# A change to a kernel

A Trainium2 kernel in raw Bass. Each change is traced through the code before it is run; then its result is given, and at the end why.

## The inputs

From the reference program:

~~~python
kernel_name = 'mk_sandwich_d2_jaxref_r4_246f1c'
~~~

The reference program's inputs, by name, type and shape:

~~~text
L0_attn_x: float32 [8, 1024, 256]
L0_attn_W_dq: float32 [256, 64]
L0_attn_W_uq: float32 [64, 256]
L0_attn_W_dkv: float32 [256, 64]
L0_attn_W_uk: float32 [64, 256]
L0_attn_W_uv: float32 [64, 256]
L0_attn_W_o: float32 [256, 256]
L0_ffn_fast_b: float32 [16, 16]
L0_ffn_w_fc: float32 [1024, 256]
L0_ffn_w_proj: float32 [256, 1024]
L0_ffn_u: float32 [1024, 16]
L0_ffn_v: float32 [16, 256]
L0_ffn_gate: float32 []
L1_attn_Wq: float32 [256, 256]
L1_attn_Wk: float32 [256, 256]
L1_attn_Wv: float32 [256, 256]
L1_attn_Wo: float32 [256, 256]
L1_attn_gamma: float32 [16]
L1_attn_beta: float32 [16]
L1_ffn_weight: float32 [256, 256]
L1_ffn_ln_gamma: float32 [256]
L1_ffn_ln_beta: float32 [256]
~~~

## The kernel

This version passes the check below. Parts that the changes do not touch are left out, as marked.

~~~python
from contextlib import ExitStack
import concourse.bass as bass
from concourse import mybir
F32 = mybir.dt.float32
BF16 = mybir.dt.bfloat16
ALU = mybir.AluOpType
ACT = mybir.ActivationFunctionType
AX = mybir.AxisListType
P = 128
EPS = 1e-5
EPS_IN = 1e-3
NEG = -3.0e38
PARTS = 3
Q_STACK = (0, 0, 1, 0, 1, 2)
K_STACK = (0, 1, 0, 2, 1, 0)
STACK = 16 * len(Q_STACK)
class Sizes:
    def __init__(self, x, w_dq, w_fc):
        self.B, self.S, self.D = x.shape
# ... lines 20 to 23 left out
        self.DC = self.D // P
        self.HC = self.HID // P
        self.TILES = self.B * self.S // P
        self.G = 4
        self.GT = self.G * P
        self.HPU = 4
        self.UPB = self.H // self.HPU
# ... lines 31 to 51 left out
class Resident:
    def __init__(self, nc, ctx, z):
# ... lines 54 to 56 left out
        self.ident = sb("ident", [P, P])
# ... lines 58 to 63 left out
        self.w_uv = sb("w_uv", [P, z.D])
# ... lines 65 to 68 left out
        self.w_qkv = sb("w_qkv", [P, z.DC, 3 * z.D])
# ... lines 70 to 77 left out
        self.bank = [self.psum[:, i, :] for i in range(8)]
        self.alone = ctx.enter_context(nc.semaphore("alone"))
        self.qk_dram = nc.dram_tensor("qk_parts", [PARTS, 2, z.B * z.D, z.S], BF16, kind="Internal").ap()
        self.v_dram = nc.dram_tensor("values", [z.UNITS, z.S, P], F32, kind="Internal").ap()
# ... lines 82 to 84 left out
def sems(nc, *names):
    return [nc.alloc_semaphore(n) for n in names]
# ... lines 87 to 89 left out
def statistics(m, dve, tiles, raw, mv, raw_done, mv_ready, n):
    for t, tile in enumerate(tiles):
        last = dve.bn_stats(raw[:, t, :], tile)
    last.then_inc(raw_done, 1)
    wait_alone(dve, raw_done, n + 1, m.alone)
    for t in range(len(tiles)):
        last = dve.bn_aggr(mv[:, t, :], raw[:, t, :])
    last.then_inc(mv_ready, 1)
def deviation(act, mv, sd, eps, mv_ready, sd_ready, n, credit=0, scale=1.0):
    act.wait_ge(mv_ready, n + 1 + credit)
    act.activation(sd[:, :], mv[:, :, 1], ACT.Sqrt, bias=eps[:, 0:1], scale=scale).then_inc(sd_ready, 1)
def inverse(dve, sd, rs, sd_ready, rs_ready, n):
    dve.wait_ge(sd_ready, n + 1)
    dve.reciprocal(rs[:, :], sd[:, :]).then_inc(rs_ready, 1)
    dve.wait_ge(rs_ready, n + 1)
def normalise(dve, out, tiles, mv, rs):
    for t, tile in enumerate(tiles):
        last = dve.tensor_scalar(out[:, t, :], tile, mv[:, t, 0:1], rs[:, t:t + 1], ALU.subtract, ALU.mult)
    return last
def turn_group(pe, z, banks, src, ident):
    for c in range(z.DC):
        for t in range(z.G):
            last = pe.transpose(banks[c][:, t * P:(t + 1) * P], src[:, t, c * P:(c + 1) * P], ident[:, :])
    return last
def staggered(eng, groups, ahead, behind, behind_first=False):
    for u in range(2):
        ahead(0, u)
    with eng.Fori(0, groups // 2 - 1) as i:
        for u in range(2):
            if behind_first:
                behind(i, u)
            ahead(i + 1, u)
            if not behind_first:
                behind(i, u)
    for u in range(2):
        behind(groups // 2 - 1, u)
def three_stages(eng, groups, order):
    rounds = groups // 2
    def round_of(i, has_last, has_now, has_next):
        for u in range(2):
            order(lambda fn: fn(i - 1, u) if has_last else None, lambda fn: fn(i, u) if has_now else None,
                  lambda fn: fn(i + 1, u) if has_next else None)
    round_of(-1, False, False, True)
    round_of(0, False, True, True)
    with eng.Fori(1, rounds - 1) as i:
        round_of(i, True, True, True)
    round_of(rounds - 1, True, True, False)
    round_of(rounds, True, False, False)
def of_group(z, x, n):
    return [x[:, bass.ds(n * z.G + t, 1), :] for t in range(z.G)]
def weights_pass(nc, z, m, a):
    with ExitStack() as ctx:
# ... lines 142 to 165 left out
        (loaded, ident_zero, ident_ready, zeros_ready, step, pe_step, drained, total_ready, total_in) = sems(
# ... lines 167 to 192 left out
        def _(pool):
            pool.memset(m.ident[:, :], 0.0).then_inc(ident_zero, 1)
# ... lines 195 to 200 left out
            pool.partition_all_reduce(total[:, :], sums[:, z.HC + z.DC:], P,
                                      bass.bass_isa.ReduceOp.add).then_inc(total_ready, 1)
# ... lines 203 to 205 left out
        def _(dve):
# ... lines 207 to 227 left out
            for name, w, dst, rows, width, at in ((T_FC, fc, fc_w, z.HC, z.D, 0),
                                                  (T_PROJ, proj, proj_w, z.DC, z.HID, z.HC)):
                view = neg[:, :].rearrange("p (r w) -> p r w", r=rows)
                for r in range(rows):
                    k = at + r
# ... lines 233 to 259 left out
            for n, (c, k) in enumerate((c, k) for c in range(z.DC) for k in range(z.HID // 512)):
# ... lines 261 to 266 left out
            for w in range(4):
                dst = m.w_qkv[:, :, w * z.D:(w + 1) * z.D] if w < 3 else m.wo1[:, :, :]
                take("qkv", lambda: dve.tensor_copy(dst, m.bank[w][:, :].rearrange("p (c n) -> p c n", c=z.DC)))
            for c in range(z.DC):
                view = m.w_qkv[:, c, 0:2 * z.D].rearrange("p (h f) -> p h f", f=z.DK)
# ... lines 272 to 276 left out
        def _(pe):
            pe.wait_ge(loaded, 16 * len(loads))
            pe.wait_ge(ident_ready, 2)
            pe.transpose(m.bank[0][0:rank, 0:rank], fast[:, :], m.ident[0:rank, 0:rank]).then_inc(pe_step, 1)
            pe.wait_ge(drained, pe_done["fast_t"])
            pe.matmul(m.bank[1][0:rank, 0:z.D], fast_t[:, :], v[:, :], start=True, stop=True).then_inc(pe_step, 1)
            for k in range(2):
                for t in range(4):
                    last = pe.transpose(m.bank[2 + k][0:rank, t * P:(t + 1) * P], u[:, 4 * k + t, :], m.ident[:, :])
# ... lines 286 to 289 left out
            for c in range(z.DC):
                for k in range(z.HID // 512):
                    for t in range(4):
                        last = pe.transpose(m.bank[4][:, t * P:(t + 1) * P],
                                            fc_w[:, 4 * k + t, c * P:(c + 1) * P], m.ident[:, :])
# ... lines 295 to 299 left out
            for g in range(z.HC // 2):
                if g >= 2:
                    pe.wait_ge(drained, done + g - 1)
                for j in range(2):
                    for c in range(z.DC):
                        col = j * z.D + c * P
                        last = pe.transpose(m.bank[6 + g % 2][:, col:col + P],
                                            proj_w[:, c, (2 * g + j) * P:(2 * g + j + 1) * P], m.ident[:, :])
                last.then_inc(pe_step, 1)
            for w in range(4):
                src = qkv[:, w, :, :] if w < 3 else wo[:, :, :]
                for c in range(z.DC):
                    for o in range(z.DC):
                        col = c * z.D + o * P
                        last = pe.transpose(m.bank[w][:, col:col + P], src[:, o, c * P:(c + 1) * P], m.ident[:, :])
                last.then_inc(pe_step, 1)
def latent_pass(nc, z, m, a):
    G, DC, GROUPS = z.G, z.DC, z.TILES // z.G
    xg = a["L0_attn_x"].rearrange("b s d -> (b s) d").rearrange("(n p) d -> p n d", p=P)
    with ExitStack() as ctx:
        def sb(name, shape, dt=F32):
            return [ctx.enter_context(nc.sbuf_tensor(f"l_{name}{u}", shape, dt)) for u in range(2)]
        raw, mv, sd, rs = sb("raw", [P, G, 6]), sb("mv", [P, G, 2]), sb("sd", [P, G]), sb("rs", [P, G])
        xn, xt, ct = sb("xn", [P, G, z.D]), sb("xt", [P, DC, z.GT]), sb("ct", [P, z.GT])
        parts, rest = sb("parts", [P, PARTS, 4, z.GT], BF16), sb("rest", [P, 4, z.GT])
        vx = sb("vx", [P, G, z.H, 32])
        x_loaded = sems(nc, "l_x_loaded0", "l_x_loaded1")
        stored = sems(nc, "l_stored0", "l_stored1")
        (raw_done, mv_ready, sd_ready, rs_ready, xn_ready, turned, xt_ready, c_ready, ct_ready, qk_ready,
         high_done, rest_done, mid_done, low_done, v_ready, vx_ready, ones_ready) = sems(
# ... lines 330 to 333 left out
        T0, CB, QK0, VB = 0, 2, 3, 7
        STORED = 16 * (PARTS * 4 + G)
        @block.sync
        def _(sp):
            for u in range(2):
                sp.sem_inc(stored[u], STORED)
            def load(i, u):
                n = 2 * i + u
                sp.wait_ge(mv_ready, n + 1)
                sp.dma_start(m.x[:, bass.ts(n, G), :], xg[:, bass.ts(n, G), :]).then_inc(x_loaded[u], 16)
            def store(i, u):
                n = 2 * i + u
                sp.wait_ge(vx_ready, 2 * n + 3)
                for t in range(G):
                    at = u * z.GT + t * P
                    sp.dma_start(m.v_dram[bass.ts(i, z.UPB), at:at + P, :].rearrange("g p k -> p g k"),
                                 vx[u][:, t, :, :].rearrange("p (g h) k -> p g (h k)", g=z.UPB)).then_inc(stored[u], 16)
                sp.wait_ge(low_done, n + 3)
                store_parts(sp, z, m, parts[u], stored[u], i, u)
            staggered(sp, GROUPS, load, store)
            for u in range(2):
                sp.wait_ge(stored[u], STORED * (GROUPS // 2 + 1))
        @block.vector
        def _(dve):
            for u in range(2):
                last = dve.memset(vx[u][:, :, :, 16:32], 1.0)
            last.then_inc(ones_ready, 1)
            dve.sem_inc(mv_ready, 2)
            dve.sem_inc(rest_done, 4)
            def norm(i, u):
                n = 2 * i + u
                dve.wait_ge(x_loaded[u], 16 * i + 16)
                tiles = of_group(z, m.x, n)
                statistics(m, dve, tiles, raw[u], mv[u], raw_done, mv_ready, n)
                inverse(dve, sd[u], rs[u], sd_ready, rs_ready, n)
                dve.wait_ge(turned, n + 1)
                normalise(dve, xn[u], tiles, mv[u], rs[u]).then_inc(xn_ready, 1)
            def split(i, u):
                n = 2 * i + u
                dve.wait_ge(low_done, n + 1)
                for j in range(4):
                    dve.wait_ge(high_done, 4 * n + j + 1)
                    dve.tensor_tensor(rest[u][:, j, :], m.bank[QK0 + j][:, :], parts[u][:, 0, j, :],
# ... lines 377 to 383 stand in the diff
            with pool.Fori(0, GROUPS // 2) as i:
                for u in range(2):
                    n = 2 * i + u
                    for j in range(4):
                        wait_alone(pool, mid_done, 4 * n + j + 1, m.alone)
                        last = pool.tensor_tensor(parts[u][:, 2, j, :], rest[u][:, j, :], parts[u][:, 1, j, :],
                                                  ALU.subtract)
                    last.then_inc(low_done, 1)
        @block.scalar
        def _(act):
            act.sem_inc(xt_ready, 1)
            act.sem_inc(ct_ready, 1)
            act.sem_inc(vx_ready, 1)
            def root(i, u):
                deviation(act, mv[u], sd[u], m.eps, mv_ready, sd_ready, 2 * i + u, credit=2)
            def take_turned(i, u):
                n = 2 * i + u
                act.wait_ge(turned, n + 3)
                act.wait_ge(c_ready, n + 1)
# ... lines 403 to 413 stand in the diff
                    act.activation(parts[u][:, 0, j, :], m.bank[QK0 + j][:, :], ACT.Copy).then_inc(high_done, 1)
                act.wait_ge(ones_ready, 1)
                for k in range(2):
                    act.wait_ge(v_ready, 2 * n + k + 5)
                    act.activation(vx[u][:, 2 * k:2 * k + 2, :, 0:16],
                                   m.bank[VB][:, :].rearrange("p (t h d) -> p t h d", t=2, d=16),
                                   ACT.Copy).then_inc(vx_ready, 1)
            for u in range(2):
                root(0, u)
# ... lines 423 to 464 stand in the diff
            eng.dma_start(m.qk_dram[part, j // 2, bass.ds(i * z.D + (j % 2) * P, P), u * z.GT:(u + 1) * z.GT],
                          parts[:, part, j, :]).then_inc(stored, 16)
def attend_pass(nc, z, m, softmax):
    tag = "a" if softmax else "b"
    RING = 3
    HPU, ST, UNITS = z.HPU, z.ST, z.UNITS
    ROUNDS = (UNITS - 2) // RING
    assert UNITS == RING * ROUNDS + 2
    ROWS = STACK + 2 if softmax else STACK
    steps = [(h, kt) for h in range(2) for kt in range(4 * (h + 1))]
    STEPS = len(steps)
    DIAG = [s for s, (h, kt) in enumerate(steps) if kt >= 4 * h]
    AHEAD = 2
    PAIRS = 2 if softmax else 3
    SLOTS = 4
    chunks = [(hd, qt, h) for hd in range(HPU) for qt in range(ST) for h in range(1 + qt // 4)]
    CH = len(chunks)
    SRING = 3
    with ExitStack() as ctx:
        def sb(name, shape, dt=F32, n=1):
            return [ctx.enter_context(nc.sbuf_tensor(f"{tag}_{name}{u}", shape, dt)) for u in range(n)]
        def sm(*names):
            return sems(nc, *[f"{tag}_{x}" for x in names])
# ... lines 488 to 492 left out
        stored = sm("stored0", "stored1")
        st_ready, p_ready, masked, pv_done, o_taken = sm("st_ready", "p_ready", "masked", "pv_done", "o_taken")
        LOADED = 16 * (2 * len(Q_STACK) + 1)
        STORED = 16 * 2 * HPU
        PV, PR, OT, STK, DR = SLOTS, PAIRS, 1, SRING, 2
        if softmax:
# ... lines 499 to 502 left out
            split, = sb("split", [P, 2, HPU * ST], BF16)
            rows, = sb("rows", [P, 2, HPU * ST], BF16)
            rows_loaded = sm(*[f"rows_loaded{r}" for r in range(RING)])
            (bias_zero, bias_ready, peak_set, s_ready, s_taken, npeak_ready, high_ready, split_ready,
             rows_ready, ones_ready) = sm("bias_zero", "bias_ready", "peak_set", "s_ready", "s_taken", "npeak_ready",
                                          "high_ready", "split_ready", "rows_ready", "ones_ready")
# ... lines 509 to 519 left out
        def all_units(eng, unit):
            with eng.Fori(0, ROUNDS) as i:
# ... lines 522 to 526 left out
        def _(sp):
            for u in range(2):
                sp.sem_inc(stored[u], STORED)
            def load(n, r):
                for tile, which, stack in ((qs[r], 0, Q_STACK), (ks[r], 1, K_STACK)):
                    for g, part in enumerate(stack):
                        src = m.qk_dram[part, which, bass.ts(n, HPU * z.DK), :]
                        sp.dma_start(tile[16 * g:16 * g + 16, :, :], src.rearrange("(h d) t -> d h t", d=z.DK)
                                     ).then_inc(loaded[r], 16)
                sp.dma_start(vs[r][:, :, :], m.v_dram[bass.ts(n, 1), :, :].rearrange("n (k p) c -> p (n k) c", p=P)
                             ).then_inc(loaded[r], 16)
            def load_rows(n, r):
                sp.wait_ge(rows_ready, n + 1)
                for k in range(2):
                    at = qs[r][STACK + k:STACK + k + 1, :, :].rearrange("o h (q b i) -> o (h q) b i", b=4, i=32)
                    for b in range(4):
                        sp.dma_start(at[:, :, b, :], rows[32 * b:32 * b + 32, k, :]).then_inc(rows_loaded[r], 16)
            def store(n, h):
                sp.wait_ge(o_taken, 2 * n + h + 1 + OT)
                for hd in range(HPU):
                    row = 32 * hd
                    sp.dma_start(m.num_dram[bass.ds(z.DK * (HPU * n + hd), z.DK), h * 512:(h + 1) * 512],
                                 osb[h][row:row + z.DK, :]).then_inc(stored[h], 16)
                    sp.dma_start(m.den_dram[bass.ds(HPU * n + hd, 1), h * 512:(h + 1) * 512],
                                 osb[h][row + z.DK:row + z.DK + 1, :]).then_inc(stored[h], 16)
# ... lines 552 to 564 left out
            for h in range(2):
                sp.wait_ge(stored[h], STORED * (UNITS + 1))
        @block.gpsimd
        def _(pool):
# ... lines 569 to 573 left out
            def unit(n, r, rnd, ahead, far):
                for d, s in enumerate(DIAG):
# ... lines 576 to 583 left out
        def _(act):
            act.sem_inc(p_ready, PR)
            act.sem_inc(o_taken, OT)
            def take_sums(n, h):
                act.wait_ge(pv_done, STEPS * n + (4, STEPS)[h] + PV)
                act.wait_ge(stored[h], STORED * n + STORED)
                act.activation(osb[h][:, :], m.bank[OB], ACT.Copy).then_inc(o_taken, 1)
            def weights(n, s):
                act.wait_ge(pv_done, STEPS * n + s + 1)
                for k in range(2):
                    act.wait_ge(st_ready, 2 * STEPS * n + 2 * s + k + 1)
                    heads = 2 if softmax or k == 0 else 1
                    at = score_bank(s, 2 * k)
                    act.activation(p[s % SLOTS][:, 2 * k:2 * k + heads, q0(s):512], m.psum[:, at:at + heads, q0(s):512],
# ... lines 598 to 611 left out
        def _(dve):
# ... lines 613 to 628 left out
            last.then_inc(ones_ready, 1)
# ... lines 630 to 645 left out
            def largest(n, before):
# ... lines 647 to 649 left out
                dve.tensor_copy(split[:, 0, :], npeak[:, :]).then_inc(high_ready, 1)
                dve.wait_ge(high_ready, n + 1)
                dve.tensor_tensor(split[:, 1, :], npeak[:, :], split[:, 0, :], ALU.subtract).then_inc(split_ready, 1)
# ... lines 653 to 668 left out
        def _(pe):
            pe.sem_inc(pv_done, PV)
            if softmax:
                pe.wait_ge(ones_ready, 1)
# ... lines 673 to 706 left out
            def unit(n, r, rnd, ahead, far):
# ... lines 708 to 718 left out
                for s in range(STEPS):
# ... lines 720 to 723 left out
                    at = (n, r, t) if t < STEPS else (n + 1, (r + 1) % RING, t - STEPS)
# ... lines 725 to 743 left out
def mix_pass(nc, z, m, wo, den_eps):
    tag = "m0" if den_eps is None else "m1"
    G, DC, GROUPS = z.G, z.DC, z.TILES // z.G
    with ExitStack() as ctx:
# ... lines 748 to 751 left out
        raw, mv, sd, rs = sb("raw", [P, G, 6]), sb("mv", [P, G, 2]), sb("sd", [P, G]), sb("rs", [P, G])
        zt = sb("zt", [P, G, z.D])
        loaded = sems(nc, f"{tag}_loaded0", f"{tag}_loaded1")
        (dens_loaded, padded, inverted, inv_stored, att_ready, y_ready, raw_done, mv_ready, sd_ready, rs_ready,
         zt_ready, added) = sems(nc, *[f"{tag}_{x}" for x in (
# ... lines 757 to 821 left out
def norm_sums(m, dve, banks, raw, mv, sd, rs, zt, y_ready, raw_done, mv_ready, sd_ready, rs_ready, added, zt_ready, n,
# ... lines 823 to 825 left out
    inverse(dve, sd, rs, sd_ready, rs_ready, n)
    if gain:
        factor, gained, ready = gain
        dve.tensor_scalar(gained[:, :], rs[:, :], factor, None, ALU.mult).then_inc(ready, 1)
        dve.wait_ge(ready, n + 1)
        rs = gained
    dve.wait_ge(added, n + 1)
    normalise(dve, zt, banks, mv, rs).then_inc(zt_ready, 1)
def add_group(pool, z, m, zt, zt_ready, added, i, u, credit):
    n = 2 * i + u
    wait_alone(pool, zt_ready, n + 1 + credit, m.alone)
    x = m.x[:, bass.ts(n, z.G), :]
    pool.tensor_tensor(x, x, zt[u][:, :, :], ALU.add).then_inc(added, 1)
def add_to_x(pool, z, m, zt, zt_ready, added, groups, credit=2):
    pool.sem_inc(added, 2)
    with pool.Fori(0, groups // 2) as i:
        for u in range(2):
            add_group(pool, z, m, zt, zt_ready, added, i, u, credit)
def mlp_pass(nc, z, m):
    G, DC, HC, GROUPS = z.G, z.DC, z.HC, z.TILES // z.G
    with ExitStack() as ctx:
        def sb(name, shape, dt=F32, n=2):
            return [ctx.enter_context(nc.sbuf_tensor(f"f_{name}{u}", shape, dt)) for u in range(n)]
        raw, mv, sd, rs = sb("raw", [P, G, 6]), sb("mv", [P, G, 2]), sb("sd", [P, G]), sb("rs", [P, G])
        raw2, mv2, sd2, rs2 = sb("raw2", [P, G, 6]), sb("mv2", [P, G, 2]), sb("sd2", [P, G]), sb("rs2", [P, G])
        xn, xt, zt = sb("xn", [P, G, z.D]), sb("xt", [P, DC, z.GT]), sb("zt", [P, G, z.D])
        relu, hid = sb("relu", [P, z.GT], n=4), sb("hid", [P, HC, z.GT])
        (raw_done, mv_ready, sd_ready, rs_ready, xn_ready, turned, xt_ready, fc_ready, relu_ready, hid_ready, y_ready,
         raw2_done, mv2_ready, sd2_ready, rs2_ready, zt_ready, added) = sems(nc, *["f_" + x for x in (
             "raw_done", "mv_ready", "sd_ready", "rs_ready", "xn_ready", "turned", "xt_ready", "fc_ready", "relu_ready",
             "hid_ready", "y_ready", "raw2_done", "mv2_ready", "sd2_ready", "rs2_ready", "zt_ready", "added")])
        block = ctx.enter_context(nc.Block())
        T0, F0, Y0 = 0, 2, 6
        banks = [m.psum[:, Y0 + t // 2, (t % 2) * z.D:(t % 2 + 1) * z.D] for t in range(G)]
        @block.vector
        def _(dve):
            dve.sem_inc(hid_ready, 4)
            dve.sem_inc(zt_ready, 1)
            def norm(i, u):
                n = 2 * i + u
                tiles = of_group(z, m.x, n)
                statistics(m, dve, tiles, raw[u], mv[u], raw_done, mv_ready, n)
                inverse(dve, sd[u], rs[u], sd_ready, rs_ready, n)
                dve.wait_ge(turned, n + 1)
                normalise(dve, xn[u], tiles, mv[u], rs[u]).then_inc(xn_ready, 1)
# ... lines 871 to 879 left out
            for u in range(2):
                norm(0, u)
            square(0, 0)
            with dve.Fori(0, GROUPS // 2 - 1) as i:
                norm(i + 1, 0)
                square(i, 1)
                out(i, 0)
                norm(i + 1, 1)
# ... lines 888 to 896 left out
        def _(act):
            act.sem_inc(xt_ready, 1)
            act.sem_inc(relu_ready, 4)
            def root(i, u):
                deviation(act, mv[u], sd[u], m.eps, mv_ready, sd_ready, 2 * i + u)
            def take_turned(i, u):
                n = 2 * i + u
                act.wait_ge(turned, n + 3)
                act.wait_ge(fc_ready, HC * n + HC)
                for c in range(DC):
                    last = act.activation(xt[u][:, c, :], m.bank[T0 + c], ACT.Copy)
                last.then_inc(xt_ready, 1)
# ... lines 909 to 916 left out
            for u in range(2):
                root(0, u)
                take_turned(0, u)
            rectify(0, 0)
            with act.Fori(0, GROUPS // 2 - 1) as i:
                root(i + 1, 0)
                rectify(i, 1)
                take_turned(i + 1, 0)
                root2(i, 0)
                root(i + 1, 1)
                rectify(i + 1, 0)
                take_turned(i + 1, 1)
# ... lines 929 to 933 left out
        def _(pe):
            pe.sem_inc(turned, 2)
            pe.sem_inc(fc_ready, 2 * HC)
            pe.sem_inc(y_ready, 2)
            def turn(i, u):
                n = 2 * i + u
                pe.wait_ge(xn_ready, n + 1)
                pe.wait_ge(xt_ready, n + 1)
                turn_group(pe, z, m.bank[T0:T0 + DC], xn[u], m.ident).then_inc(turned, 1)
            def hidden(i, u):
                n = 2 * i + u
                pe.wait_ge(xt_ready, n + 2)
                for j in range(HC):
                    pe.wait_ge(relu_ready, HC * n + j + 1)
                    for c in range(DC):
                        last = pe.matmul(m.bank[F0 + j % 4], m.w_fc[:, c, j * P:(j + 1) * P], xt[u][:, c, :],
                                         start=(c == 0), stop=(c == DC - 1))
                    last.then_inc(fc_ready, 1)
            def project(i, u):
                n = 2 * i + u
                pe.wait_ge(zt_ready, n + 1)
                pe.wait_ge(hid_ready, HC * n + HC + 4)
                for t, bank in enumerate(banks):
                    for j in range(HC):
                        last = pe.matmul(bank, hid[u][:, j, t * P:(t + 1) * P], m.w_proj[:, j, :], start=(j == 0),
                                         stop=(j == HC - 1))
                last.then_inc(y_ready, 1)
            for u in range(2):
                turn(0, u)
            hidden(0, 0)
            with pe.Fori(0, GROUPS // 2 - 1) as i:
                hidden(i, 1)
                turn(i + 1, 0)
                project(i, 0)
                hidden(i + 1, 0)
                turn(i + 1, 1)
                project(i, 1)
            hidden(GROUPS // 2 - 1, 1)
            for u in range(2):
                project(GROUPS // 2 - 1, u)
def features_pass(nc, z, m):
    G, DC, GROUPS, H2 = z.G, z.DC, z.TILES // z.G, 2 * z.H
    W = 2 * z.D
    with ExitStack() as ctx:
        def sb(name, shape, dt=F32):
            return [ctx.enter_context(nc.sbuf_tensor(f"g_{name}{u}", shape, dt)) for u in range(2)]
        raw, mv, sd, rs = sb("raw", [P, G, 6]), sb("mv", [P, G, 2]), sb("sd", [P, G]), sb("rs", [P, G])
        xn, xt = sb("xn", [P, G, z.D]), sb("xt", [P, DC, z.GT])
        qk, sq = sb("qk", [P, G, W]), sb("sq", [P, W])
        var, hsd, hrs = sb("var", [P, G, H2]), sb("hsd", [P, G, H2]), sb("hrs", [P, G, H2])
        feat = sb("feat", [P, 4, z.GT])
        parts = sb("parts", [P, PARTS, 4, z.GT], BF16)
        rest = ctx.enter_context(nc.sbuf_tensor("g_rest", [P, 4, z.GT], F32))
        vx = sb("vx", [P, G, z.H, 32])
        stored = sems(nc, "g_stored0", "g_stored1")
        (raw_done, mv_ready, sd_ready, rs_ready, xn_ready, turned, xt_ready, qk_ready, qk_taken, sq_ready, var_ready,
         hsd_ready, hrs_ready, qn_ready, ft_ready, feat_ready, high_done, rest_done, mid_done, low_done, v_ready,
         vx_ready, ones_ready) = sems(nc, *["g_" + x for x in (
             "raw_done", "mv_ready", "sd_ready", "rs_ready", "xn_ready", "turned", "xt_ready", "qk_ready", "qk_taken",
             "sq_ready", "var_ready", "hsd_ready", "hrs_ready", "qn_ready", "ft_ready", "feat_ready", "high_done",
             "rest_done", "mid_done", "low_done", "v_ready", "vx_ready", "ones_ready")])
        block = ctx.enter_context(nc.Block())
        T0, Q0, VB, F0 = 0, 2, 4, 5
        STORED = 16 * (PARTS * 4 + G)
        @block.sync
        def _(sp):
            for u in range(2):
                sp.sem_inc(stored[u], STORED)
            with sp.Fori(0, GROUPS // 2) as i:
                for u in range(2):
                    n = 2 * i + u
                    sp.wait_ge(vx_ready, 2 * n + 3)
                    for t in range(G):
                        at = u * z.GT + t * P
                        sp.dma_start(m.v_dram[bass.ts(i, z.UPB), at:at + P, :].rearrange("g p k -> p g k"),
                                     vx[u][:, t, :, :].rearrange("p (g h) k -> p g (h k)", g=z.UPB)).then_inc(stored[u], 16)
                    sp.wait_ge(low_done, n + 2)
                    store_parts(sp, z, m, parts[u], stored[u], i, u)
            for u in range(2):
                sp.wait_ge(stored[u], STORED * (GROUPS // 2 + 1))
        @block.vector
        def _(dve):
            for u in range(2):
                last = dve.memset(vx[u][:, :, :, 16:32], 1.0)
# ... lines 1018 to 1036 stand in the diff
                for t in range(G):
                    view = qk[u][:, t, :].rearrange("p (h f) -> p h f", f=z.DK)
                    last = dve.tensor_tensor(view, view, hrs[u][:, t, :].unsqueeze(2).to_broadcast([P, H2, z.DK]), ALU.mult)
                last.then_inc(qn_ready, 1)
            def split(i, u):
                n = 2 * i + u
                dve.wait_ge(feat_ready, 4 * n + 6)
                dve.wait_ge(stored[u], STORED * i + STORED)
                dve.tensor_copy(parts[u][:, 0, :, :], feat[u][:, :, :]).then_inc(high_done, 1)
                dve.wait_ge(high_done, n + 1)
                dve.wait_ge(low_done, n + 1)
# ... lines 1048 to 1054 stand in the diff
            with pool.Fori(0, GROUPS // 2) as i:
                for u in range(2):
                    n = 2 * i + u
                    wait_alone(pool, mid_done, n + 1, m.alone)
                    pool.tensor_tensor(parts[u][:, 2, :, :], rest[:, :, :], parts[u][:, 1, :, :], ALU.subtract
                                       ).then_inc(low_done, 1)
        @block.scalar
        def _(act):
            act.sem_inc(xt_ready, 1)
            act.sem_inc(qk_taken, 2)
            act.sem_inc(feat_ready, 2)
            act.sem_inc(vx_ready, 1)
            def root(i, u):
                deviation(act, mv[u], sd[u], m.eps, mv_ready, sd_ready, 2 * i + u)
            def take_turned(i, u):
                n = 2 * i + u
                act.wait_ge(turned, n + 3)
                act.wait_ge(v_ready, 2 * n + 2)
                for c in range(DC):
                    last = act.activation(xt[u][:, c, :], m.bank[T0 + c], ACT.Copy)
                last.then_inc(xt_ready, 1)
            def take_heads(i, u):
                n = 2 * i + u
                act.wait_ge(ft_ready, 4 * n + 4)
                for t in range(G):
                    act.wait_ge(qk_ready, G * n + t + 1)
# ... lines 1081 to 1092 stand in the diff
            def take_features(i, u):
                n = 2 * i + u
                act.wait_ge(rest_done, n + 1)
                for j in range(4):
# ... lines 1097 to 1104 stand in the diff
            pe.sem_inc(v_ready, 4)
            pe.sem_inc(ft_ready, 8)
            def turn(i, u):
                n = 2 * i + u
                pe.wait_ge(xn_ready, n + 1)
                pe.wait_ge(xt_ready, n + 1)
                turn_group(pe, z, m.bank[T0:T0 + DC], xn[u], m.ident).then_inc(turned, 1)
            def project(i, u):
                n = 2 * i + u
                pe.wait_ge(xt_ready, n + 2)
                for t in range(G):
                    pe.wait_ge(qk_taken, G * n + t + 1)
                    for c in range(DC):
# ... lines 1118 to 1131 stand in the diff
                for j in range(4):
                    pe.wait_ge(feat_ready, 4 * n + j + 1)
                    for t in range(G):
                        last = pe.transpose(m.bank[F0 + j % 2][:, t * P:(t + 1) * P], qk[u][:, t, j * P:(j + 1) * P],
                                            m.ident[:, :])
                    last.then_inc(ft_ready, 1)
            three_stages(pe, GROUPS, lambda last, now, next: (last(turn_features), now(project), next(turn)))
def scale_pass(nc, z, m, normed):
    G, GROUPS = z.G, z.TILES // z.G
    with ExitStack() as ctx:
        def sb(name, shape, dt=F32):
            return [ctx.enter_context(nc.sbuf_tensor(f"s_{name}{u}", shape, dt)) for u in range(2)]
        raw, mv, sd, rs = sb("raw", [P, G, 6]), sb("mv", [P, G, 2]), sb("sd", [P, G]), sb("rs", [P, G])
        (raw_done, mv_ready, sd_ready, rs_ready, inner_ready, gained, normed_ready, peaked) = sems(
            nc, *["s_" + x for x in ("raw_done", "mv_ready", "sd_ready", "rs_ready", "inner_ready", "gained",
                                     "normed_ready", "peaked")])
        block = ctx.enter_context(nc.Block())
        @block.vector
        def _(dve):
            def measure(i, u):
                n = 2 * i + u
                statistics(m, dve, of_group(z, m.x, n), raw[u], mv[u], raw_done, mv_ready, n)
            def divide(i, u):
                n = 2 * i + u
                inverse(dve, sd[u], rs[u], sd_ready, rs_ready, n)
                for t, (dst, tile) in enumerate(zip(of_group(z, normed, n), of_group(z, m.x, n))):
                    last = dve.tensor_scalar(dst, tile, mv[u][:, t, 0:1], rs[u][:, t:t + 1], ALU.subtract, ALU.mult)
                last.then_inc(inner_ready, 1)
            def largest(n):
                dve.wait_ge(normed_ready, n + 1)
                dve.tensor_reduce(m.peaks[:, bass.ds(n, 1)], normed[:, bass.ts(n, G), :], AX.XY, ALU.max,
                                  apply_absolute_value=True).then_inc(peaked, 1)
            for u in range(2):
                measure(0, u)
            for u in range(2):
                divide(0, u)
                measure(1, u)
            with dve.Fori(1, GROUPS // 2 - 1) as i:
                for u in range(2):
                    divide(i, u)
                    measure(i + 1, u)
# ... lines 1173 to 1179 left out
        def _(pool):
            with pool.Fori(0, GROUPS // 2) as i:
                for u in range(2):
                    n = 2 * i + u
                    wait_alone(pool, inner_ready, n + 1, m.alone)
                    view = normed[:, bass.ts(n, G), :]
# ... lines 1186 to 1191 left out
        def _(act):
            with act.Fori(0, GROUPS // 2) as i:
                for u in range(2):
                    deviation(act, mv[u], sd[u], m.eps_both, mv_ready, sd_ready, 2 * i + u, scale=1.0 + EPS_IN)
def ternary_pass(nc, z, m, normed, out):
    G, DC, GROUPS = z.G, z.DC, z.TILES // z.G
    QB, EPS = 128.0, 1e-5
    og = out.rearrange("b s d -> (b s) d").rearrange("(n p) d -> p n d", p=P)
    with ExitStack() as ctx:
        def sb(name, shape, dt=F32):
            return [ctx.enter_context(nc.sbuf_tensor(f"t_{name}{u}", shape, dt)) for u in range(2)]
        raw, mv, sd, rs = sb("raw", [P, G, 6]), sb("mv", [P, G, 2]), sb("sd", [P, G]), sb("rs", [P, G])
        grs, xt, zt = sb("grs", [P, G]), sb("xt", [P, DC, z.GT]), sb("zt", [P, G, z.D])
# ... lines 1205 to 1207 left out
        stored = sems(nc, "t_stored0", "t_stored1")
        (peak_ready, gamma_ready, setup, capped, turned, xt_ready, y_ready, raw_done, mv_ready, sd_ready, rs_ready,
         grs_ready, zt_ready, added) = sems(nc, *["t_" + x for x in (
             "peak_ready", "gamma_ready", "setup", "capped", "turned", "xt_ready", "y_ready", "raw_done", "mv_ready",
             "sd_ready", "rs_ready", "grs_ready", "zt_ready", "added")])
        block = ctx.enter_context(nc.Block())
        T0 = 0
# ... lines 1215 to 1218 left out
        def _(sp):
            with sp.Fori(0, GROUPS // 2) as i:
                for u in range(2):
                    n = 2 * i + u
                    sp.wait_ge(added, n + 3)
                    sp.dma_start(og[:, bass.ts(n, G), :], m.x[:, bass.ts(n, G), :]).then_inc(stored[u], 16)
            for u in range(2):
                sp.wait_ge(stored[u], 16 * (GROUPS // 2))
        @block.vector
        def _(dve):
# ... lines 1229 to 1241 left out
            dve.sem_inc(xt_ready, 2)
            dve.sem_inc(zt_ready, 2)
            def cap(i, u):
                n = 2 * i + u
                dve.wait_ge(turned, n + 1)
                dve.tensor_scalar(cap_in[u][:, :, :], normed[:, bass.ts(n, G), :], factor[:, 0:1], QB - EPS, ALU.mult,
                                  ALU.min).then_inc(capped, 1)
            def floor(i, u):
                n = 2 * i + u
                dve.wait_ge(turned, n + 3)
                dve.wait_ge(y_ready, n + 1)
                for c in range(DC):
                    last = dve.tensor_scalar(xt[u][:, c, :], m.bank[T0 + 2 * u + c], EPS - QB, None, ALU.max)
                last.then_inc(xt_ready, 1)
            def norm(i, u):
                norm_sums(m, dve, banks(u), raw[u], mv[u], sd[u], rs[u], zt[u], y_ready, raw_done, mv_ready, sd_ready,
                          rs_ready, added, zt_ready, 2 * i + u, 2, gain=(gain[:, 0:1], grs[u], grs_ready))
            three_stages(dve, GROUPS, lambda last, now, next: (last(norm), next(cap), now(floor)))
        @block.gpsimd
        def _(pool):
            pool.wait_ge(peak_ready, 1)
            pool.partition_all_reduce(gamma[:, :], peak[:, :], P, bass.bass_isa.ReduceOp.max).then_inc(gamma_ready, 1)
            add_to_x(pool, z, m, zt, zt_ready, added, GROUPS)
        @block.scalar
        def _(act):
            act.wait_ge(setup, SETUP)
            with act.Fori(0, GROUPS // 2) as i:
                for u in range(2):
                    deviation(act, mv[u], sd[u], m.eps, mv_ready, sd_ready, 2 * i + u, scale=gain2[:, 0:1])
        @block.tensor
        def _(pe):
            pe.sem_inc(y_ready, 2)
            pe.sem_inc(turned, 2)
            def turn(i, u):
                n = 2 * i + u
                pe.wait_ge(capped, n + 1)
                pe.wait_ge(xt_ready, n + 1)
                for c in range(DC):
                    for t in range(G):
                        src = cap_in[u][:, t, c * P:(c + 1) * P]
                        last = pe.transpose(m.bank[T0 + 2 * u + c][:, t * P:(t + 1) * P], src, m.ident[:, :])
                last.then_inc(turned, 1)
            def project(i, u):
                n = 2 * i + u
                pe.wait_ge(xt_ready, n + 3)
                pe.wait_ge(zt_ready, n + 1)
                for t, bank in enumerate(banks(u)):
                    for c in range(DC):
                        last = pe.matmul(bank, xt[u][:, c, t * P:(t + 1) * P], m.w_ter[:, c, :], start=(c == 0),
                                         stop=(c == DC - 1))
                last.then_inc(y_ready, 1)
# ... lines 1293 to 1311 left out
~~~

## The check

Each version is built for the chip and then run in the instruction-level simulator with its race detector on. The run must end, and the outputs must be finite and agree with the reference within bounds. A version can fail by a data race, a semaphore race, a deadlock, NaN or inf, wrong values, a read of memory that it has not written, or a refusal by the build. The simulator fills memory that was never written with NaN and refuses most reads of bytes that still belong to an earlier tile. The race detector takes semaphore waits and drains, with what follows from them, as order. Queue order serves between TensorE's matmuls and transposes, except in the row-tile case below; on another engine it does not order a compute instruction's write after an earlier compute instruction's read, whatever the distance. It also counts as data races, when nothing orders them, two engines on one PSUM bank and 32-partition quadrant, reads included; two matmuls from different row tiles of one tiling mode into one bank and quadrant; and two Pool instructions in which different Q7 cores both read or both write the same 16 partitions, the cores being counted from each operand's start partition. A wait on an engine's compute instruction covers its earlier compute instructions. Most reads of SBUF or PSUM bytes last written under another tensor's name are refused, padding included.

## Change 1, to the kernel above

~~~diff
--- before.py
+++ after.py
@@ -377,7 +377,7 @@
                                       ALU.subtract).then_inc(rest_done, 1)
                     dve.wait_ge(rest_done, 4 * n + j + 5)
                     dve.tensor_copy(parts[u][:, 1, j, :], rest[u][:, j, :]).then_inc(mid_done, 1)
-            staggered(dve, GROUPS, norm, split, behind_first=True)
+            staggered(dve, GROUPS, norm, split)
         @block.gpsimd
         def _(pool):
             pool.sem_inc(low_done, 2)
@@ -403,11 +403,13 @@
                 for c in range(DC):
                     last = act.activation(xt[u][:, c, :], m.bank[T0 + c][:, :], ACT.Copy)
                 last.then_inc(xt_ready, 1)
-            def rest_of_group(i, u):
+            def take_down(i, u):
                 n = 2 * i + u
                 act.wait_ge(c_ready, n + 3)
                 act.wait_ge(v_ready, 2 * n + 2)
                 act.activation(ct[u][:, :], m.bank[CB][:, :], ACT.Copy).then_inc(ct_ready, 1)
+            def take_heads(i, u):
+                n = 2 * i + u
                 act.wait_ge(stored[u], STORED * i + STORED)
                 for j in range(4):
                     act.wait_ge(qk_ready, 4 * n + j + 1)
@@ -423,42 +425,67 @@
                 take_turned(0, u)
             with act.Fori(0, GROUPS // 2 - 1) as i:
                 for u in range(2):
-                    rest_of_group(i, u)
+                    take_down(i, u)
                     root(i + 1, u)
+                    take_heads(i, u)
                     take_turned(i + 1, u)
             for u in range(2):
-                rest_of_group(GROUPS // 2 - 1, u)
+                take_down(GROUPS // 2 - 1, u)
+                take_heads(GROUPS // 2 - 1, u)
         @block.tensor
         def _(pe):
             pe.sem_inc(turned, 2)
             pe.sem_inc(c_ready, 2)
             pe.sem_inc(v_ready, 4)
-            def turn(i, u):
-                n = 2 * i + u
-                pe.wait_ge(xn_ready, n + 1)
-                pe.wait_ge(xt_ready, n + 1)
-                turn_group(pe, z, m.bank[T0:T0 + DC], xn[u], m.ident).then_inc(turned, 1)
-            def project(i, u):
+            def turn(i, u, c):
+                n = 2 * i + u
+                if c == 0:
+                    pe.wait_ge(xn_ready, n + 1)
+                    pe.wait_ge(xt_ready, n + 1)
+                for t in range(G):
+                    last = pe.transpose(m.bank[T0 + c][:, t * P:(t + 1) * P], xn[u][:, t, c * P:(c + 1) * P],
+                                        m.ident[:, :])
+                if c == DC - 1:
+                    last.then_inc(turned, 1)
+            def down(i, u):
                 n = 2 * i + u
                 pe.wait_ge(xt_ready, n + 2)
                 pe.wait_ge(ct_ready, n + 1)
                 for c in range(DC):
                     last = pe.matmul(m.bank[CB][:, :], m.w_down[:, c, :], xt[u][:, c, :], start=(c == 0), stop=(c == DC - 1))
                 last.then_inc(c_ready, 1)
+            def heads(i, u):
+                n = 2 * i + u
                 pe.wait_ge(ct_ready, n + 2)
                 for j in range(4):
                     w = (m.w_uq, m.w_uk)[j // 2]
                     pe.wait_ge(rest_done, 4 * n + j + 1)
                     pe.matmul(m.bank[QK0 + j][:, :], w[:, (j % 2) * P:(j % 2 + 1) * P], ct[u][:, :],
                               start=True, stop=True).then_inc(qk_ready, 1)
+            def values(i, u, k):
+                n = 2 * i + u
+                pe.wait_ge(vx_ready, 2 * n + k + 1)
+                for t in range(2):
+                    cols = slice((2 * k + t) * P, (2 * k + t + 1) * P)
+                    last = pe.matmul(m.bank[VB][:, t * z.D:(t + 1) * z.D], ct[u][:, cols], m.w_uv[:, :],
+                                     start=True, stop=True)
+                last.then_inc(v_ready, 1)
+            for u in range(2):
+                for c in range(DC):
+                    turn(0, u, c)
+            with pe.Fori(0, GROUPS // 2 - 1) as i:
+                for u in range(2):
+                    down(i, u)
+                    turn(i + 1, u, 0)
+                    heads(i, u)
+                    values(i, u, 0)
+                    turn(i + 1, u, 1)
+                    values(i, u, 1)
+            for u in range(2):
+                down(GROUPS // 2 - 1, u)
+                heads(GROUPS // 2 - 1, u)
                 for k in range(2):
-                    pe.wait_ge(vx_ready, 2 * n + k + 1)
-                    for t in range(2):
-                        cols = slice((2 * k + t) * P, (2 * k + t + 1) * P)
-                        last = pe.matmul(m.bank[VB][:, t * z.D:(t + 1) * z.D], ct[u][:, cols], m.w_uv[:, :],
-                                         start=True, stop=True)
-                    last.then_inc(v_ready, 1)
-            staggered(pe, GROUPS, turn, project, behind_first=True)
+                    values(GROUPS // 2 - 1, u, k)
 def store_parts(eng, z, m, parts, stored, i, u):
     for part in range(PARTS):
         for j in range(4):
@@ -1018,19 +1045,22 @@
             last.then_inc(ones_ready, 1)
             dve.sem_inc(var_ready, 2)
             dve.sem_inc(rest_done, 2)
+            def measure(i, u):
+                n = 2 * i + u
+                statistics(m, dve, of_group(z, m.x, n), raw[u], mv[u], raw_done, mv_ready, n)
             def norm(i, u):
                 n = 2 * i + u
-                tiles = of_group(z, m.x, n)
-                statistics(m, dve, tiles, raw[u], mv[u], raw_done, mv_ready, n)
                 inverse(dve, sd[u], rs[u], sd_ready, rs_ready, n)
                 dve.wait_ge(turned, n + 1)
-                normalise(dve, xn[u], tiles, mv[u], rs[u]).then_inc(xn_ready, 1)
-            def scale_heads(i, u):
+                normalise(dve, xn[u], of_group(z, m.x, n), mv[u], rs[u]).then_inc(xn_ready, 1)
+            def sum_squares(i, u):
                 n = 2 * i + u
                 for t in range(G):
                     dve.wait_ge(sq_ready, G * n + t + 1)
                     dve.tensor_reduce(var[u][:, t, :], sq[t % 2][:, :].rearrange("p (h f) -> p h f", f=z.DK), AX.X,
                                       ALU.add).then_inc(var_ready, 1)
+            def scale_heads(i, u):
+                n = 2 * i + u
                 dve.wait_ge(hsd_ready, n + 1)
                 dve.reciprocal(hrs[u][:, :, :], hsd[u][:, :, :]).then_inc(hrs_ready, 1)
                 dve.wait_ge(hrs_ready, n + 1)
@@ -1048,7 +1078,8 @@
                 dve.tensor_tensor(rest[:, :, :], feat[u][:, :, :], parts[u][:, 0, :, :], ALU.subtract).then_inc(rest_done, 1)
                 dve.wait_ge(rest_done, n + 3)
                 dve.tensor_copy(parts[u][:, 1, :, :], rest[:, :, :]).then_inc(mid_done, 1)
-            three_stages(dve, GROUPS, lambda last, now, next: (last(split), next(norm), now(scale_heads)))
+            three_stages(dve, GROUPS, lambda last, now, next: (next(measure), now(sum_squares), next(norm), last(split),
+                                                               now(scale_heads)))
         @block.gpsimd
         def _(pool):
             pool.sem_inc(low_done, 1)
@@ -1081,12 +1112,15 @@
                     act.wait_ge(var_ready, G * n + t + 1)
                     act.activation(sq[t % 2][:, :], m.bank[Q0 + t % 2], ACT.Square).then_inc(sq_ready, 1)
                     act.activation(qk[u][:, t, :], m.bank[Q0 + t % 2], ACT.Copy).then_inc(qk_taken, 1)
-                act.wait_ge(ones_ready, 1)
-                act.wait_ge(stored[u], STORED * i + STORED)
-                for k in range(2):
-                    act.wait_ge(v_ready, 2 * n + k + 5)
-                    act.activation(vx[u][:, 2 * k:2 * k + 2, :, 0:16],
-                                   m.bank[VB].rearrange("p (t h d) -> p t h d", t=2, d=16), ACT.Copy).then_inc(vx_ready, 1)
+                    if t % 2:
+                        act.wait_ge(ones_ready, 1)
+                        act.wait_ge(stored[u], STORED * i + STORED)
+                        act.wait_ge(v_ready, 2 * n + t // 2 + 5)
+                        act.activation(vx[u][:, t - 1:t + 1, :, 0:16],
+                                       m.bank[VB].rearrange("p (t h d) -> p t h d", t=2, d=16), ACT.Copy
+                                       ).then_inc(vx_ready, 1)
+            def root_of_heads(i, u):
+                n = 2 * i + u
                 act.wait_ge(var_ready, G * n + G + 2)
                 act.activation(hsd[u][:, :, :], var[u][:, :, :], ACT.Sqrt, bias=m.eps[:, 0:1], scale=1.0 / z.DK
                                ).then_inc(hsd_ready, 1)
@@ -1097,8 +1131,8 @@
                     act.wait_ge(ft_ready, 4 * n + j + 9)
                     act.activation(feat[u][:, j, :], m.bank[F0 + j % 2], ACT.Identity, bias=m.beta_col[:, 0:1],
                                    scale=m.gamma_col[:, 0:1]).then_inc(feat_ready, 1)
-            three_stages(act, GROUPS, lambda last, now, next: (last(take_features), next(root), now(take_heads),
-                                                               next(take_turned)))
+            three_stages(act, GROUPS, lambda last, now, next: (last(take_features), now(take_heads), next(root),
+                                                               now(root_of_heads), next(take_turned)))
         @block.tensor
         def _(pe):
             pe.sem_inc(turned, 2)
@@ -1118,14 +1152,13 @@
                         last = pe.matmul(m.bank[Q0 + t % 2], xt[u][:, c, t * P:(t + 1) * P], m.w_qkv[:, c, 0:W],
                                          start=(c == 0), stop=(c == DC - 1))
                     last.then_inc(qk_ready, 1)
-                for k in range(2):
-                    pe.wait_ge(vx_ready, 2 * n + k + 1)
-                    for t in range(2):
-                        for c in range(DC):
-                            cols = slice((2 * k + t) * P, (2 * k + t + 1) * P)
-                            last = pe.matmul(m.bank[VB][:, t * z.D:(t + 1) * z.D], xt[u][:, c, cols],
-                                             m.w_qkv[:, c, W:W + z.D], start=(c == 0), stop=(c == DC - 1))
-                    last.then_inc(v_ready, 1)
+                    if t % 2:
+                        pe.wait_ge(vx_ready, 2 * n + t // 2 + 1)
+                        for k, tile in enumerate((t - 1, t)):
+                            for c in range(DC):
+                                last = pe.matmul(m.bank[VB][:, k * z.D:(k + 1) * z.D], xt[u][:, c, tile * P:(tile + 1) * P],
+                                                 m.w_qkv[:, c, W:W + z.D], start=(c == 0), stop=(c == DC - 1))
+                        last.then_inc(v_ready, 1)
             def turn_features(i, u):
                 n = 2 * i + u
                 pe.wait_ge(qn_ready, n + 1)
~~~

### Trace

1. The diff, hunk by hunk.
 - Latent DVE: `staggered` loses `behind_first`, so norm(i+1,u) now precedes split(i,u).
 - Latent ACT: `rest_of_group` becomes `take_down` (bank CB to ct) and `take_heads` (QK banks to parts, VB to vx), with root(i+1,u) between them.
 - Latent PE: `turn` is divided by c. `project` becomes `down`, `heads` and `values`, with the turns of i+1 interleaved.
 - Features DVE: `norm` becomes `measure` and `norm`, and `scale_heads` becomes `sum_squares` and `scale_heads`. The new order is next(measure), now(sum_squares), next(norm), last(split), now(scale_heads).
 - Features ACT: the vx copies, with their `ones_ready`, `stored` and `v_ready` waits, move inside the t loop at odd t. `root_of_heads` is separated.
 - Features PE: the value matmuls into VB move inside the t loop at odd t.

2. Latent PSUM. Does the divided turn overwrite T0 or T0+1 before ACT has read them? For turn(1,0,0), n=2, `pe.wait_ge(xt_ready, n + 1)` asks for 3. That is credit 1 plus take_turned of groups 0 and 1, so both banks have been read. turn(...,1) is later on the same queue and inherits that wait. `turned` rises only at c=1, and DC is 2 (T0=0, CB=2), so one increment per group remains. Closed.

3. Latent xt, ct and xn.
 - take_turned(1,0) writes xt[0] after `c_ready, n + 1` = 3, which is credit 2 plus down(0,0). Its reader has finished.
 - take_down(1,0) writes ct[0] after `v_ready, 2 * n + 2` = 6, which is credit 4 plus both values of group 0. The heads precede them on PE, and the Trainium skill's TensorE page says matmuls complete in program order.
 - normalise(1,0) writes xn[0] after `turned` 3, which is turn(0,0).
 - All three are ordered.

4. Latent waits as a cycle, first trip, u=0.
 - DVE: norm(1,0) needs load(1,0) and root(1,0). ACT reaches root(1,0) after take_down(0,0), which needs only down(0,0) and v_ready 2 (credit 4).
 - PE: turn(1,0,0) then passes. heads(0,0) needs rest_done 1 to 4, all credit. values(0,0,0) needs vx_ready 1, which is credit.
 - ACT: take_heads(0,0) runs, and values(0,0,1) gets vx_ready 2.
 - DVE: split(0,0) follows on high_done.
 - SP: store(0,0) needs vx_ready 3 and low_done 3, both reachable, and then load(1,1) issues.
 - For u=1, heads(0,1) needs rest_done 5 to 8 from split(0,0), which precedes norm(1,1). Nothing circular.
 - Middle trip: turn(2,0,0) needs norm(2,0), whose load follows store(0,1), which needs split(0,1). DVE has split(0,1) before norm(2,0).
 - Last: down, heads and values alternate with take_down and take_heads, and split(last,0) feeds heads(last,1).
 - The latent pass runs through.

5. Latent DVE write after read. mv[u] is rewritten by bn_aggr of n+2 after `wait_alone(dve, raw_done, ...)`, a wait on a later DVE instruction than normalise(n), so it covers that read. raw[u] of n+2 is written after the other parity's rs_ready wait, which is later than bn_aggr(n). Ordered.

6. Features, value matmuls on PE. For n=0, t=1, `vx_ready, 2 * n + t // 2 + 1` = 1 is credit. For t=3 it is 2, so ACT must have copied VB once. ACT does that after t=1, once `v_ready, 2 * n + t // 2 + 5` = 5 arrives (credit 4 plus one). PE at t=2 waits qk_taken 3, credit 2 plus t=0. The PE and ACT counts agree within round 0. With i=0 the `stored` wait asks for STORED, the credit, so it passes.

7. Features, round 1, u=0: n=2 for `now`, group 0 for `last`. What does the moved line `act.wait_ge(stored[u], STORED * i + STORED)` require?
 - With i=1 it asks for 2*STORED. SP gave STORED as credit, and one group adds 16*(12+4) = STORED. So every DMA of group 0 must have finished, the 12 of `store_parts` included.
 - SP issues those after `sp.wait_ge(low_done, n + 2)`, which is low_done 2 for group 0. The credit is 1 (`pool.sem_inc(low_done, 1)`), so Pool's subtract for group 0 is required.
 - Pool waits `mid_done, n + 1` = 1, which only split(0,0) raises on DVE.

8. Where is split(0,0) on DVE? In round 0 `has_last` is False, so `last(split)` does nothing there. It first runs in round 1, u=0, in the order measure(2,0), sum_squares(1,0), norm(2,0), split(0,0). So sum_squares(1,0) stands in front of it.

 sum_squares(1,0) with G=4 waits `dve.wait_ge(sq_ready, G * n + t + 1)`: 9, 10, 11, 12. ACT gives sq_ready no credit in its printed `sem_inc` lines, and no printed DVE line does.

9. ACT in round 1, u=0, run by hand.
 - take_features(0,0): rest_done 1 is within credit 2. ft_ready 9 to 12 is credit 8 plus turn_features(0,0), which needs qn_ready 1 from scale_heads(0,0) of round 0. It completes.
 - take_heads(1,0): ft_ready 4*2+4 = 12 is met. At t=0, var_ready 9 is met by credit 2 plus group 0 and group 1's eight sums less one; Square raises sq_ready to 9. At t=1 it rises to 10.
 - At t=1, `if t % 2` holds: ones_ready passes, then stored[0] >= 2*STORED blocks.
 - sq_ready 11 is raised only at t=2, behind that wait.

 Correction to the t=0 count: var_ready stands at 2 + 8 = 10 after groups 0 and 1, so the request for 9 is met without that subtraction.

10. Could the cycle open anywhere? DVE consumes sq_ready 9 and 10, then waits at t=2 for 11. ACT waits for stored[0]; SP waits for low_done 2; Pool waits for mid_done 1; mid_done needs split(0,0), behind DVE's wait. DVE and ACT queues issue in order (strict FIFO in the Trainium skill's engine page), so split cannot pass sum_squares and t=2 cannot pass t=1.

 The first part of stored[0], the 4 vx stores of group 0, does arrive, but adds only 64 of 256. In the old order split(0,0) came first on DVE, and ACT reached the `stored` wait after all four sq increments. No timing avoids the new cycle.

11. Remaining places, briefly. `root_of_heads` waits var_ready G*n+G+2, all four sums, and precedes scale_heads correctly. The `measure`/`norm` division keeps mv before root. Operands, banks and shapes are unchanged, so no build rule is newly touched. The printed lines suffice to establish the cycle.

12. Weighing: the latent pass is sound by the traced counts. The features pass closes a certain cycle in round 1 for u=0: ACT `stored` wait, SP `low_done`, Pool `mid_done`, DVE `split` behind `sum_squares`, ACT `sq_ready`. It is met on every schedule and before any output is written. No race was found earlier. The forecast is a deadlock.

Verdict before the run: it deadlocks (chance of passing: 3 in 100).

### Result

The version deadlocked.

~~~text
DeadlockException: Deadlock detected!
simulate(): machine quiescent with 22 timeline(s) still parked — deadlock:
  Core 0: PL waits for DVE, DVE waits for ACT, ACT waits for SP, SP waits for PL.
  The program has branches, so an instruction said to be still to come may never run.
  Core 0: PL is stuck at I-7471 (EventSemaphore, just before kernel.py:1090): g_mid_done (Sem121) is 0 and must be >= 1. DVE I-7289 (TensorCopy, kernel.py:1080) would add 1, but comes 16 instructions after I-7253, where DVE is stuck; 5 more instructions would add to it.
  Core 0: DVE is stuck at I-7253 (TensorReduce, kernel.py:1060): g_sq_ready (Sem112) is 10 and must be >= 11. ACT I-7605 (Activation, kernel.py:1113) adds 1 on each pass of its loop, and ACT is stuck in that loop at I-12832; 15 more instructions would add to it.
  Core 0: ACT is stuck at I-12832 (FusedRegOps, just before kernel.py:1119): g_stored0 (Sem101) is 320 and must be >= 512. SP I-6900 (DMACopy, kernel.py:1035) adds 
~~~

## Trying a fix

Steps 7 to 10 found this cycle: `g_stored0` at 320 of 512 is credit 256 plus 64, `g_mid_done` is 0, `g_sq_ready` is 10 of 11. The repair must put `last(split)` ahead of `now(sum_squares)`; that keeps the early vx copies. The message's end is cut.

~~~diff
--- before.py
+++ after.py
@@ -1079,5 +1079,5 @@
                 dve.wait_ge(rest_done, n + 3)
                 dve.tensor_copy(parts[u][:, 1, :, :], rest[:, :, :]).then_inc(mid_done, 1)
-            three_stages(dve, GROUPS, lambda last, now, next: (next(measure), now(sum_squares), next(norm), last(split),
+            three_stages(dve, GROUPS, lambda last, now, next: (next(measure), last(split), now(sum_squares), next(norm),
                                                                now(scale_heads)))
         @block.gpsimd
~~~

`split(0,0)` now needs only `take_features(0,0)`, which ACT runs before `take_heads(1,0)`; Pool and SP can then bring `stored[0]` to 512, and `sq_ready` climbs. `measure` still precedes `root`, and `norm` follows `sum_squares`, as ACT's order needs. Counts and buffers are unchanged, and the waits still guard `rest`, `parts`, `mv` and `vx`. A race in the features pass or later, hidden by the early stop, is the remaining risk, and a modest one. Chance of passing: 90 in 100.

The patched version passed the check.

The run confirms that the new DVE order opens the ring and that the whole change passes; the patched version was not run on a chip. It cures the fault and gives up running `sum_squares` ahead of `split`. "The repair must put" is too strong: the ACT wait could count the value stores alone. "needs only" omits `stored[u]` and `low_done`, both met by credit. No run tested a hunk alone.

## Why change 1 failed

The deciding rule is the code's own waits with each engine's program order; the Trainium skill's TensorE page gives ACT and DVE strict FIFO queues. Before the change, `split` stood first on DVE, which alone keeps the ring open. On ACT the `stored` wait followed all four squares and `next(root)` stood before `now(take_heads)`; these two together also keep it open. The later wait alone would not: in the new orders `norm` stands before `split` on DVE and needs `root`, which would still be behind the `stored` wait on ACT. A chip would hang on the same waits (not run).

The trace in hindsight. Steps 7 to 10 decided it and reached the real cause. Step 9's "less one" is false: groups 0 and 1 give eight sums, so `var_ready` is 10 with the credit of 2; the step corrects this itself. The patched version passed with the latent hunks unchanged, race detector on, which agrees with steps 2 to 5.

To carry over. When a semaphore wait is moved earlier inside a loop, list every increment that the wait requires and check that none of them depends on work queued behind a wait for something that the waiting engine has still to produce.
